# Last output tile of the expert layer computed, combined and stored in two column halves across two PSUM banks

A Trainium2 kernel in raw Bass, reviewed for correctness before it was run.

## The reference

~~~python
import numpy as np
import jax
import jax.numpy as jnp
def _softmax(x, axis=-1):
    return jax.nn.softmax(x, axis=axis)
def _gelu(x):
    return jax.nn.gelu(x, approximate=True)
def _silu(x):
    return jax.nn.silu(x)
def _sigmoid(x):
    return jax.nn.sigmoid(x)
def _layernorm(x, axis=-1, eps=1e-05):
    m = jnp.mean(x, axis=axis, keepdims=True)
    v = jnp.var(x, axis=axis, keepdims=True)
    return (x - m) / jnp.sqrt(v + eps)
def _scatter_add(tgt, idx, src, axis=0):
    return tgt.at[idx].add(src)
def _segment_sum(src, seg, n):
    return jax.ops.segment_sum(src, seg, n)
kernel_name = 'mk_adaln_ffn_d1_seqx_r4_50c2d7'
def setup_inputs(seed: int=0):
    np.random.seed(seed)
    _w = jnp.asarray
    def _rec_inputs():
        import jax
        import jax.numpy as jnp
        _rk = jax.random.key(seed)
        x = -1.394e-06 + 0.9999 * jax.random.normal(jax.random.fold_in(_rk, 1), (16, 256, 512), jnp.float32)
        _lenS = 256 - jax.random.randint(jax.random.fold_in(_rk, 7), (16,), 0, max(1, 256 // 4) + 1, jnp.int32)
        _lenS2 = 256 - jax.random.randint(jax.random.fold_in(_rk, 8), (16,), 0, max(1, 256 // 4) + 1, jnp.int32)
        cond_2048 = -0.00499425 + 1.0058 * jax.random.normal(jax.random.fold_in(_rk, 11), (16, 512), jnp.float32)
        return (x, cond_2048)
    x, cond_2048 = _rec_inputs()
    def _L0_cond_setup():
        import jax, jax.numpy as jnp
        import numpy as np
        B, T, D = (16, 128, 512)
        key = jax.random.key(seed)
        k0, k1, k2, k3 = jax.random.split(key, 4)
        scale = 1.0 / np.sqrt(D)
        return {'initial_state': jax.random.normal(k0, (B, D), jnp.float32), 'inputs': jax.random.normal(k1, (B, T, D), jnp.float32), 'W_ih': jax.random.normal(k2, (D, 3 * D), jnp.float32) * scale, 'W_hh': jax.random.normal(k3, (D, 3 * D), jnp.float32) * scale, 'b_ih': jnp.zeros((3 * D,), jnp.float32), 'b_hh': jnp.zeros((3 * D,), jnp.float32)}
    _L0_cond_all = _L0_cond_setup()
    _L0_cond_in = {k: v for k, v in _L0_cond_all.items() if k in ('W_ih', 'W_hh', 'b_ih', 'b_hh')}
    del _L0_cond_all
    def _L0_ffn_setup():
        import jax, jax.numpy as jnp
        import numpy as np
        NUM_EXPERTS = 16
        C = 1.0
        key = jax.random.key(seed)
        k1, k2, k3 = jax.random.split(key, 3)
        b, s, h = (4, 512, 512)
        return {'x': jax.random.normal(k1, (b, s, h), dtype=jnp.float32), 'router_w': jax.random.normal(k2, (h, NUM_EXPERTS), dtype=jnp.float32) * 0.02, 'router_b': jnp.zeros((NUM_EXPERTS,), dtype=jnp.float32), 'expert_w': jax.random.normal(k3, (h, h), dtype=jnp.float32) * 0.02, 'expert_b': jnp.zeros((h,), dtype=jnp.float32)}
    _L0_ffn_all = _L0_ffn_setup()
    _L0_ffn_in = {k: v for k, v in _L0_ffn_all.items() if k in ('router_w', 'router_b', 'expert_w', 'expert_b')}
    del _L0_ffn_all
    return {'x': x, 'cond_2048': cond_2048, 'L0_cond_W_ih': _L0_cond_in['W_ih'], 'L0_cond_W_hh': _L0_cond_in['W_hh'], 'L0_cond_b_ih': _L0_cond_in['b_ih'], 'L0_cond_b_hh': _L0_cond_in['b_hh'], 'L0_ffn_router_w': _L0_ffn_in['router_w'], 'L0_ffn_router_b': _L0_ffn_in['router_b'], 'L0_ffn_expert_w': _L0_ffn_in['expert_w'], 'L0_ffn_expert_b': _L0_ffn_in['expert_b']}
def reference(x, cond_2048, L0_cond_W_ih, L0_cond_W_hh, L0_cond_b_ih, L0_cond_b_hh, L0_ffn_router_w, L0_ffn_router_b, L0_ffn_expert_w, L0_ffn_expert_b):
    import jax
    import jax.numpy as jnp
    def _L0_cond_ref(initial_state, inputs, W_ih, W_hh, b_ih, b_hh):
        import jax, jax.numpy as jnp
        import numpy as np
        B, T, D = (16, 128, 512)
        def cell(h, x):
            gi = x @ W_ih + b_ih
            gh = h @ W_hh + b_hh
            i_r, i_z, i_n = jnp.split(gi, 3, axis=-1)
            h_r, h_z, h_n = jnp.split(gh, 3, axis=-1)
            r = jax.nn.sigmoid(i_r + h_r)
            z = jax.nn.sigmoid(i_z + h_z)
            n = jnp.tanh(i_n + r * h_n)
            h_new = (1.0 - z) * n + z * h
            return (h_new, h_new)
        xs = jnp.swapaxes(inputs, 0, 1)
        _, hs = jax.lax.scan(cell, initial_state, xs)
        return jnp.swapaxes(hs, 0, 1)
    def _L0_ffn_ref(x, router_w, router_b, expert_w, expert_b):
        import jax, jax.numpy as jnp
        import numpy as np
        NUM_EXPERTS = 16
        C = 1.0
        b, s, h = x.shape
        bs = b * s
        k = min(int(bs * C / NUM_EXPERTS), bs)
        xf = x.reshape(bs, h)
        logits = xf @ router_w + router_b
        S = jax.nn.softmax(logits, axis=-1)
        G, idx = jax.lax.top_k(S.T, k)
        tokens = xf[idx]
        out = jnp.einsum('ekh,hd->ekd', tokens, expert_w) + expert_b
        weighted = G[..., None] * out
        y = jnp.zeros((bs, h), dtype=x.dtype).at[idx.reshape(-1)].add(weighted.reshape(-1, h))
        return y.reshape(b, s, h)
    x = x + _L0_ffn_ref(_L0_cond_ref(cond_2048, x, L0_cond_W_ih, L0_cond_W_hh, L0_cond_b_ih, L0_cond_b_hh), L0_ffn_router_w, L0_ffn_router_b, L0_ffn_expert_w, L0_ffn_expert_b)
    return x
_drawn_inputs = setup_inputs
def setup_inputs(seed=0):
    import zlib
    import numpy as np
    out = dict(_drawn_inputs(seed))
    spreads = {'L0_cond_b_ih': (0.0, 0.8),
     'L0_cond_b_hh': (0.0, 0.8),
     'L0_ffn_router_b': (0.0, 0.8),
     'L0_ffn_expert_b': (0.0, 0.718)}
    factors = {'cond_2048': 8.0, 'L0_cond_W_hh': 4.561, 'L0_ffn_router_w': 3.627}
    for name, (base, spread) in spreads.items():
        noise = np.random.default_rng([zlib.crc32(name.encode()), seed]).standard_normal(out[name].shape)
        drawn = base * np.exp(spread * noise) if base else spread * noise
        out[name] = jnp.asarray(drawn.astype(out[name].dtype))
    for name, factor in factors.items():
        out[name] = (out[name] * factor).astype(out[name].dtype)
    return out
~~~

## The kernel before

This version passed the check below.

Parts that the change does not touch are left out, as marked.

~~~python
import concourse.bass as bass
from concourse import mybir
from contextlib import ExitStack
def gru_expert_choice_kernel(nc, x, cond, w_ih, w_hh, b_ih, b_hh, router_w, router_b, expert_w, expert_b, out):
    F32, F16, BF16, U16 = mybir.dt.float32, mybir.dt.float16, mybir.dt.bfloat16, mybir.dt.uint16
    ALU = mybir.AluOpType
    ACT = mybir.ActivationFunctionType
    AX = mybir.AxisListType
    B, T, D = x.shape
    NE = router_w.shape[1]
    P = 128
    Q = 32
    J = P // Q
    K = D // P
    KH = K // 2
    G = 3
    S = Q // B
    TT = P // B
    NT = T // TT
    NB = T // S
    CAP = (B * T) // NE
    NG = 4
    NI = P // NE
    QUAD = 4
    SEG = B * NG
    HC = KH * Q
    IN, R_, Z_, HN = 0, HC, 2 * HC, 3 * HC
    GC = 4 * HC
    PAIRS = 3
    GROUP = 2 * S
    GROUPS = T // GROUP
    UPPER_ROUNDS, LOWER_ROUNDS = 14 // 2, 16 // 2
    XS = 16
    SOFT_AT, EXP_AT = [4, 5, 6, 12, 13, 14, 15], 7
    PAD = P
    IN_LOOP = 12
    UNITS = K * 4
    FIRST = 18
    PORTIONS = [4, 3, 3, 3, 3]
    TURN = GROUP * len(PORTIONS)
    BANKS = 6
    LAST_UNITS, SOFTMAX_UNITS, ROUND_UNITS, SHORT_UNITS = [3, 6, 6, 6], 20, 10, 4
    EVACUATED = 9
    IN_PSUM = IN_LOOP + EVACUATED
    PSUM_PLACES = [0, 1, 2, 3, 4, 9, 14, 18, 22, 27, 31]
    stored_tiles, psum_tiles = iter(range(IN_PSUM)), iter(range(IN_PSUM, NT))
    OUT_ORDER = [next(psum_tiles if i in PSUM_PLACES else stored_tiles) for i in range(NT)]
    FFN_LOADS = (3 + NI + K) * 16
    X_DMAS = J * S * 16
    x_blocks = x.rearrange("b (n r j) (k i c) -> n i r b (j k) c", j=J, r=S, k=K, i=J)
    x_rows = x.rearrange("b (n t) d -> n b t d", t=TT)
    out_rows = out.rearrange("b (n t) d -> n b t d", t=TT)
    ctx = ExitStack()
    with ctx:
        def sb(name, shape, dt=F32):
            return ctx.enter_context(nc.sbuf_tensor(name, shape, dt))
        def pb(name, shape):
            return ctx.enter_context(nc.psum_tensor(name, shape, F32))
        def sem(name):
            return ctx.enter_context(nc.semaphore(name))
        whh = sb("whh", [P, K, G, D])
        wih = sb("wih", [P, K, 1 + G, D])
        we = sb("we", [P, K, D])
        wr = sb("wr", [P, 2, K, Q])
        be = sb("be", [P, D])
        br = sb("br", [P, 1])
        bias = sb("bias", [P, 2, GC])
        zeros = sb("zeros", [P, SEG])
        zeros16 = sb("zeros16", [P, D], BF16)
# ... lines 70 to 85 left out
        new_n = [sb(f"new_n{a}", [P, KH, B]) for a in range(2)]
        def tile(n):
            return tok[:, PAD + n * D:PAD + (n + 1) * D]
        x_first = tile(NT - 2)
# ... lines 90 to 94 left out
        xs = sb("xs", [P, XS, D])
        def xs_tile(n):
            late = n - XS
            if late < 0:
# ... lines 99 to 129 left out
        R = sb("R", [P, SEG], F16)
# ... lines 131 to 142 left out
        weight_ps = gates[1][1][:, 2 * SEG:2 * SEG + NG * NI]
        def bank(n):
            return ffn_ps if n < IN_LOOP else ffn_ring[(n - IN_LOOP) % BANKS]
        wih_loaded = [sem(f"wih_loaded{kc}") for kc in range(K)]
# ... lines 147 to 176 left out
        p1_copied = sem("p1_copied")
        p6_done = sem("p6_done")
        p6_copied = sem("p6_copied")
        p5_done = sem("p5_done")
        p5_taken = sem("p5_taken")
        p5_added = sem("p5_added")
        p7_done = sem("p7_done")
        p7_taken = sem("p7_taken")
        p7_added = sem("p7_added")
        gh_done = [sem(f"gh_done{a}") for a in range(2)]
        th_ready = [sem(f"th_ready{a}") for a in range(2)]
        u_ready = [sem(f"u_ready{a}") for a in range(2)]
        v_ready = [sem(f"v_ready{a}") for a in range(2)]
        n_ready = [sem(f"n_ready{a}") for a in range(2)]
        zT_ready = [sem(f"zT_ready{a}") for a in range(2)]
        nT_ready = [sem(f"nT_ready{a}") for a in range(2)]
        new_n_ready = [sem(f"new_n_ready{a}") for a in range(2)]
        h_ready = [sem(f"h_ready{a}") for a in range(2)]
        half_h_ready = sem("half_h_ready")
        ffn_preset = sem("ffn_preset")
        ffn_done = sem("ffn_done")
        ffn_stored = sem("ffn_stored")
        log_done = sem("log_done")
        soft = sem("soft")
        log_taken = sem("log_taken")
        soft_exp = sem("soft_exp")
        shifted = sem("shifted")
        cand_ready = sem("cand_ready")
        cnt_own = sem("cnt_own")
        cnt_all = sem("cnt_all")
        thr_moved = sem("thr_moved")
        thr_turned = sem("thr_turned")
        key_ready = sem("key_ready")
        cnt_act = sem("cnt_act")
        reached_ready = sem("reached_ready")
        R_ready = sem("R_ready")
        R_summed = sem("R_summed")
        chosen_ready = sem("chosen_ready")
        weight_done = sem("weight_done")
        xs_loaded = [sem(f"xs_loaded{p}") for p in range(4)]
        out_ready = sem("out_ready")
        stored = sem("stored")
        ctx.enter_context(nc.allow_low_precision(reason="whole numbers of at most D, exact in float16"))
        block = ctx.enter_context(nc.Block())
        @block.sync
        def _(sp):
            def load_x(n):
                for i in range(J):
                    for r in range(S):
                        rows = slice(Q * i + B * r, Q * i + B * (r + 1))
                        sp.dma_start(x_in[rows, n % 2, :].rearrange("p (jk c) -> p jk c", c=Q),
                                     x_blocks[n, i, r]).then_inc(x_loaded[n % 2], 16)
            sp.dma_start(x_first, x_rows[0]).then_inc(first_loaded, 16)
            for kc in range(K):
                sp.dma_start(wih[:, kc, 1:, :].rearrange("p g d -> p (g d)"),
                             w_ih[kc * P:(kc + 1) * P, :]).then_inc(wih_loaded[kc], 16)
            for kc in range(K):
                sp.dma_start(whh[:, kc, :, :].rearrange("p g d -> p (g d)"),
                             w_hh[kc * P:(kc + 1) * P, :]).then_inc(whh_loaded[kc], 16)
            sp.wait_ge(whh_loaded[K - 1], 16)
            load_x(1)
            sp.wait_ge(start_zeroed, 2)
            for hi in range(2):
                sp.dma_start(wr[:, hi, :, hi * NE:(hi + 1) * NE],
                             router_w.rearrange("(k p) e -> p k e", p=P)).then_inc(ffn_w_loaded, 16)
            for i in range(NI):
                sp.dma_start(br[i * NE:(i + 1) * NE, :],
                             router_b.rearrange("(e o) -> e o", o=1)).then_inc(ffn_w_loaded, 16)
            sp.dma_start(be[:, :], expert_b.partition_broadcast(P)).then_inc(ffn_w_loaded, 16)
            def load_xs(n):
                sp.dma_start(xs_tile(n), x_rows[n]).then_inc(xs_loaded[n // 8], 16)
            for n in range(2, NT):
                if n >= 3:
                    sp.wait_ge(xT_ready, (n - 1) * K)
                load_x(n)
                if n == 2:
                    for k in range(K):
                        sp.wait_ge(h_ready[1], 4 + k)
                        sp.dma_start(we[:, k, :], expert_w[k * P:(k + 1) * P, :]).then_inc(ffn_w_loaded, 16)
                if n - 2 < XS:
                    load_xs(n - 2)
            sp.wait_ge(gh_done[1], T)
            for n in range(XS, NT):
                if n > XS:
                    sp.wait_ge(cnt_all, n - XS)
                load_xs(n)
            for i in range(0, NT, 2):
                sp.wait_ge(out_ready, i + 1)
                sp.dma_start(out_rows[OUT_ORDER[i]], tile(OUT_ORDER[i])).then_inc(stored, 16)
            sp.wait_ge(stored, NT * 16)
        @block.gpsimd
        def _(pool):
            step = 0
            def then_step(ins):
                nonlocal step
                step += 1
                ins.then_inc(masks_step, 1)
                pool.wait_ge(masks_step, step)
            def fill(out_, columns, p):
                return nc.gpsimd.affine_select(out=out_, in_=out_, pattern=[*[[0, c] for c in columns], [-1, NE]],
                                               compare_op=ALU.not_equal, fill=1.0, base=-p, channel_multiplier=1)
            nc.gpsimd.memset(ones, 1.0).then_inc(ones_ready, 1)
            then_step(nc.gpsimd.memset(ident, 0.0))
            nc.gpsimd.affine_select(out=ident, in_=ident, pattern=[[-1, P]], compare_op=ALU.not_equal, fill=1.0, base=0,
                                    channel_multiplier=1).then_inc(ident_ready, 1)
            nc.gpsimd.memset(tok[:, 0:PAD], 0.0).then_inc(pad_cleared, 1)
            then_step(nc.gpsimd.memset(same_expert[:, :], 0.0))
            then_step(nc.gpsimd.memset(before[:, :], 0.0))
            then_step(nc.gpsimd.memset(group_of[:, :], 1.0))
            for i in range(NI):
                then_step(fill(same_expert[:, :], [NI], NE * i))
# ... lines 288 to 300 left out
        def _(act):
            act.dma_start(bih[:, 0, :], b_ih.rearrange("(o g c) -> o g c", o=1, g=G)[:, 2]).then_inc(b_loaded, 16)
            act.dma_start(bih[:, 1:, :], b_ih.rearrange("(o g c) -> o g c", o=1, g=G)[:, 0:2]).then_inc(b_loaded, 16)
            act.dma_start(bhh, b_hh.rearrange("(o g c) -> o g c", o=1, g=G)).then_inc(b_loaded, 16)
            act.dma_start(h0, cond).then_inc(h0_loaded, 16)
            act.wait_ge(start_zeroed, 1)
            nc.scalar.activation(warm[:, 1:2], warm[:, 0:1], ACT.Tanh)
            def preset_bank(ps, a):
# ... lines 309 to 314 left out
            def copy_p1(g):
                act.wait_ge(p1_done, g)
                first, second = gates[2 * g % PAIRS]
                nc.scalar.activation(second[:, IN:HN], first[:, IN:HN], ACT.Copy).then_inc(p1_copied, 1)
            def copy_p6(g):
                third, fourth = gates[(2 * g + 1) % PAIRS]
                if g == 1:
                    act.wait_ge(bias_turned, 1)
                preset_bank(fourth, 1).then_inc(fourth_preset, 1)
                preset_hn(third, 0)
                act.wait_ge(p6_done, g)
                nc.scalar.activation(third[:, IN:HN], gates[2 * g % PAIRS][1][:, IN:HN], ACT.Copy).then_inc(p6_copied, 1)
            def take_p5(g):
                act.wait_ge(p5_done, g)
                nc.scalar.activation(p5[:, :], gates[(2 * g + 1) % PAIRS][1][:, IN:HN], ACT.Copy).then_inc(p5_taken, 1)
            def take_p7(g):
                act.wait_ge(p7_done, g)
                nc.scalar.activation(p7[:, :], gates[(2 * g + 1) % PAIRS][0][:, IN:HN], ACT.Copy).then_inc(p7_taken, 1)
            def tanh_rz(t, a):
                act.wait_ge(gh_done[a], t + 1)
                nc.scalar.activation(th[a][:, :, :].rearrange("p g c -> p (g c)"), gates[t // S % PAIRS][a][:, R_:HN], ACT.Tanh,
                                     scale=0.5).then_inc(th_ready[a], 1)
            def tanh_n(t, a):
                act.wait_ge(v_ready[a], t + 1)
                nc.scalar.activation(n_t[a][:, :], v[a][:, :], ACT.Tanh).then_inc(n_ready[a], 1)
            def preset_ffn(n):
                earlier = [m for m in range(min(n, IN_PSUM)) if bank(m) is bank(n)]
                if earlier:
                    act.wait_ge(ffn_stored, earlier[-1] + 1)
                nc.scalar.activation(bank(n)[:, :], be[:, :], ACT.Copy).then_inc(ffn_preset, 1)
            def store_ffn(n):
                act.wait_ge(ffn_done, n + 1)
                act.wait_ge(log_done, n // QUAD + 1)
                nc.scalar.activation(tile(n), bank(n)[:, :], ACT.Copy).then_inc(ffn_stored, 1)
            def exp_scores(g):
                act.wait_ge(shifted, g + 1)
                nc.scalar.activation(scores, scores, ACT.Exp).then_inc(soft_exp, 1)
            act.wait_ge(bias_summed, 1)
            for a in range(2):
                nc.scalar.activation(bias[:, a, :], gates[0][a][:, 0:GC], ACT.Copy).then_inc(bias_ready, 1)
            act.wait_ge(bias_ready, 2)
            for a in range(2):
                preset_bank(gates[1][a], a).then_inc(preset[a], 1)
            act.wait_ge(h0_ready, 1)
            begin_group(1)
            for t in range(T):
# ... lines 361 to 377 left out
                if t == FIRST - GROUP:
                    act.wait_ge(ffn_w_loaded, FFN_LOADS)
                    preset_ffn(0)
                n, portion = divmod(t - FIRST + GROUP, TURN)
# ... lines 382 to 389 left out
                    preset_ffn(IN_LOOP + 3)
                    store_ffn(IN_LOOP - 1)
                    preset_ffn(IN_LOOP + 4)
            preset_ffn(IN_LOOP + 5)
            exp_scores(NG - 1)
            def count_third(r, key):
                act.wait_ge(cand_ready, r)
                nc.scalar.activation(junk[2], key, ACT.Sign, bias=cand[:, 2:3],
                                     accum_out=cnt[:, 2:3]).then_inc(cnt_act, 1)
            for r in range(1, UPPER_ROUNDS + LOWER_ROUNDS + 1):
                if r == 1 or r == UPPER_ROUNDS + 1:
                    act.wait_ge(key_ready, NG if r == 1 else NG + 1)
                count_third(r, upper if r <= UPPER_ROUNDS else lower)
                if r % 2:
                    store_ffn(IN_LOOP + r // 2)
                else:
                    preset_ffn(IN_LOOP + BANKS + r // 2 - 1)
            preset_ffn(IN_LOOP + EVACUATED + BANKS - 2)
            store_ffn(IN_PSUM - 1)
            preset_ffn(IN_PSUM + BANKS - 1)
            for i in range(NT):
                if OUT_ORDER[i] >= IN_PSUM and OUT_ORDER[i] + BANKS < NT:
                    act.wait_ge(out_ready, i + 1)
                    preset_ffn(OUT_ORDER[i] + BANKS)
                if i % 2:
                    act.wait_ge(out_ready, i + 1)
                    act.dma_start(out_rows[OUT_ORDER[i]], tile(OUT_ORDER[i])).then_inc(stored, 16)
        @block.tensor
        def _(pe):
            def by_tile(w, kc, a):
                return w[:, kc, 0:G, a * HC * J:(a + 1) * HC * J].rearrange("p g (k j c) -> p j g k c", j=J, c=Q)
            def project(q, a, kc):
                for j in range(J):
                    mm = nc.tensor.matmul(gates[q][a][Q * j:Q * (j + 1), IN:HN].rearrange("b (g k c) -> b g k c", g=G, k=KH),
                                          xT[:, 0, kc, Q * q:Q * (q + 1)], by_tile(wih, kc, a)[:, j],
                                          start=False, stop=(kc == K - 1), skip_group_check=True)
                return mm
            def product(ps, rows, columns):
                for k in range(KH):
                    for j in range(J):
                        mm = nc.tensor.matmul(ps[Q * j:Q * (j + 1), IN:HN].rearrange("b (g k c) -> b g k c", g=G, k=KH),
                                              rows(k), columns(k, j), start=False, stop=(k == KH - 1), skip_group_check=True)
                return mm
            def part(half, a):
                return lambda k, j: by_tile(wih, half * KH + k, a)[:, j]
            def t3(k, j):
                return wih[:, 0:G, G, k * HC * J:(k + 1) * HC * J].rearrange("p g (k j c) -> p j g k c", j=J, c=Q)[:, j]
            def w_sum(i):
                return lambda k, j: w_sums[:, i, k, :, :].rearrange("p g (k j c) -> p j g k c", j=J, c=Q)[:, j]
            def x_part(g, block, half):
                n, first = g // 2, (g % 2 * 2 + block) * Q
                return lambda k: xT[:, n % 2, half * KH + k, first:first + Q]
# ... lines 442 to 472 left out
            def recurrent(t, a, kc):
# ... lines 474 to 484 left out
                if kc == K - 1:
                    mm.then_inc(gh_done[a], 1)
            def step(t):
                if t:
                    pe.wait_ge(h_ready[0], t)
                else:
                    pe.wait_ge(h0_ready, 1)
                if t == 0:
                    for kc in range(K):
                        pe.wait_ge(whh_loaded[kc], 16)
                        for a in range(2):
                            recurrent(t, a, kc)
                    return
                for kc in range(KH):
                    recurrent(t, 0, kc)
                if t % S == 1:
                    pe.wait_ge(v_ready[1], t)
                recurrent(t, 1, 0)
                pe.wait_ge(h_ready[1], t)
                for kc in range(KH, K):
                    recurrent(t, 0, kc)
                for kc in range(1, K):
                    recurrent(t, 1, kc)
            unit = 0
            def expert(units, widest=1):
                nonlocal unit
                last = min(unit + units, NT * UNITS)
                while unit < last:
                    n, kc, quarter = unit // UNITS, unit % UNITS // 4, unit % 4
                    width = widest if quarter == 0 and unit + widest <= last else 1
                    unit += width
                    cols = slice(quarter * P, (quarter + width) * P)
                    if kc == 0 and quarter == 0:
                        pe.wait_ge(ffn_preset, n + 1)
                    for j in range(J):
                        mm = nc.tensor.matmul(bank(n)[Q * j:Q * (j + 1), cols], tile(n)[:, kc * P + Q * j:kc * P + Q * (j + 1)],
                                              we[:, kc, cols], start=False, stop=(kc == K - 1), skip_group_check=True)
                    if kc == K - 1 and quarter + width == 4:
                        mm.then_inc(ffn_done, 1)
            def router(quad):
                g, hi = quad // 2, quad % 2
                if hi == 0 and g:
                    pe.wait_ge(log_taken, g)
                for kc in range(K):
                    if quad == NT // QUAD - 1 and kc % KH == 0:
                        pe.wait_ge(h_ready[kc // KH], T)
                    for j in range(J):
                        mm = nc.tensor.matmul(log_ps[Q * j:Q * (j + 1), g, :], wr[:, hi, kc, :],
                                              tile(quad * QUAD + j)[:, kc * P:(kc + 1) * P],
                                              start=False, stop=(kc == K - 1), skip_group_check=True)
                mm.then_inc(log_done, 1)
            def set_bits(ps):
                for j in range(J):
                    mm = nc.tensor.matmul(ps[Q * j:Q * (j + 1), :], zeros16[:, 0:Q], zeros16[:, :], start=True, stop=True,
                                          skip_group_check=True)
                return mm
            pe.wait_ge(zeros16_ready, 1)
            for ps in (ffn_ps, gates[2][0], gates[0][0], gates[0][1], gates[1][0], gates[1][1], gates[2][1],
                       log_ps[:, :, :].rearrange("p g c -> p (g c)")):
                set_bits(ps)
            pe.wait_ge(ident_ready, 1)
            pe.wait_ge(first_loaded, 16)
            for k in range(K):
                mm = nc.tensor.matmul(ffn_ps[:, k * P:(k + 1) * P], x_first[:, k * P:(k + 1) * P], ident,
                                      start=False, stop=True, skip_group_check=True)
            mm.then_inc(x_first_turned, 1)
            pe.wait_ge(h0_loaded, 16)
            for k in range(K):
                mm = nc.tensor.matmul(gates[2][0][:, k * B:(k + 1) * B], h0[:, k * P:(k + 1) * P], ident[0:B, 0:B],
                                      start=False, stop=True, skip_group_check=True)
            mm.then_inc(h0_turned, 1)
            pe.wait_ge(ones_ready, 1)
            pe.wait_ge(b_loaded, 3 * 16)
            for a in range(2):
                for b, first in ((bih, IN), (bhh, R_)):
                    for j in range(J):
                        mm = nc.tensor.matmul(gates[0][a][Q * j:Q * (j + 1), first:first + G * HC]
                                              .rearrange("b (g k c) -> b g k c", g=G, k=KH), ones,
                                              b[:, :, a * HC * J:(a + 1) * HC * J].rearrange("p g (k j c) -> p j g k c", j=J, c=Q)[:, j],
                                              start=False, stop=(b is bhh), skip_group_check=True)
            mm.then_inc(bias_summed, 1)
            pe.wait_ge(xT_ready, K)
            for q in range(2):
                for a in range(2):
                    pe.wait_ge(bias_ready if q == 0 else preset[a], a + 1 if q == 0 else 1)
                for kc in range(K):
                    pe.wait_ge(wih_turned, kc + 1)
                    for a in range(2):
                        mm = project(q, a, kc)
                    if q == 1 and kc == KH - 1:
                        mm.then_inc(plain_used, 1)
            pe.wait_ge(pad_cleared, 1)
            for t in range(T):
# ... lines 578 to 592 left out
            def sum_counts(own, third=None):
# ... lines 594 to 597 left out
                nc.tensor.matmul(cnt_ps[:, 0:c], same_expert[:, :], cnt[:, 0:c],
                                 start=True, stop=True).then_inc(cnt_all, 1)
            pe.wait_ge(masks_ready, 1)
            for r in range(1, UPPER_ROUNDS + 1):
                sum_counts(r, r)
                expert(ROUND_UNITS if r < UPPER_ROUNDS else SHORT_UNITS)
            sum_counts(UPPER_ROUNDS + 1)
            expert(ROUND_UNITS)
            for r in range(UPPER_ROUNDS + 2, UPPER_ROUNDS + LOWER_ROUNDS + 2):
                sum_counts(r, r - 1)
                expert(ROUND_UNITS if r < UPPER_ROUNDS + LOWER_ROUNDS + 1 else SHORT_UNITS)
            sum_counts(UPPER_ROUNDS + LOWER_ROUNDS + 2)
            expert(SHORT_UNITS)
            pe.wait_ge(R_ready, 1)
            nc.tensor.matmul(R_total_ps, same_expert[:, :], R[:, :], start=True, stop=True)
            nc.tensor.matmul(R_before_ps, before[:, :], R[:, :], start=True, stop=True).then_inc(R_summed, 1)
            expert(ROUND_UNITS + SHORT_UNITS)
            for g in range(NG):
                pe.wait_ge(chosen_ready, g + 1)
                mm = nc.tensor.matmul(weight_ps[:, g * NI:(g + 1) * NI], chosen[:, g * P:(g + 1) * P],
                                      group_of[:, :], start=True, stop=True, skip_group_check=True)
            mm.then_inc(weight_done, 1)
            expert(NT * UNITS, widest=4)
        @block.vector
        def _(dve):
            V = nc.vector
            V.memset(zeros16[:, :], 0.0).then_inc(zeros16_ready, 1)
            V.memset(warm[:, :], 0.0).then_inc(start_zeroed, 1)
            V.memset(wr[:, :, :, :], 0.0).then_inc(start_zeroed, 1)
            V.memset(zeros[:, :], 0.0)
            def turn_x(n, k):
                if k == 0:
                    dve.wait_ge(x_loaded[n % 2], (n + 1) // 2 * X_DMAS)
                V.transpose(xT[:, n % 2, k, :].rearrange("p (r j b) -> p j r b", r=S, j=J),
                            x_in[:, n % 2, :].rearrange("p (j k c) -> p k j c", j=J, k=K)[:, k]).then_inc(xT_ready, 1)
            def sum_x(n, i):
                by_part = xT[:, n % 2, :, :].rearrange("p (half k) (g block q) -> p half block k g q", half=2, g=2, block=2)
                a11, a21, a12, a22 = (by_part[:, half, block] for half in range(2) for block in range(2))
                s1, s2 = (xS[:, n % 2, c] for c in range(2))
                in0, in1, op = {1: (a21, a22, ALU.add), 2: (s1, a11, ALU.subtract), 3: (a11, a21, ALU.subtract),
                                4: (a12, s2, ALU.subtract)}[i]
                if i == 1:
                    dve.wait_ge(xT_ready, (n + 1) * K)
                if i == 2 or i == 4:
                    dve.wait_ge(xS_ready, n * 4 + i // 2)
                V.tensor_tensor(xS[:, n % 2, i - 1], in0, in1, op).then_inc(xS_ready, 1)
            def add_p5(g):
                dve.wait_ge(p5_taken, g)
                second = gates[2 * g % PAIRS][1]
                V.tensor_tensor(second[:, IN:HN], second[:, IN:HN], p5[:, :], ALU.add).then_inc(p5_added, 1)
            def add_p7(g):
                dve.wait_ge(p7_taken, g)
                fourth = gates[(2 * g + 1) % PAIRS][1]
                V.tensor_tensor(fourth[:, IN:HN], fourth[:, IN:HN], p7[:, :], ALU.add).then_inc(p7_added, 1)
            dve.wait_ge(x_first_turned, 1)
            for k in range(K):
# ... lines 654 to 657 left out
            dve.wait_ge(h0_ready, 1)
            V.tensor_scalar(half_h[:, :, :], h0_t.rearrange("p (k b) -> p k b", k=K), 0.5, None, ALU.mult).then_inc(half_h_ready, 1)
            for kc in range(K):
                dve.wait_ge(wih_loaded[kc], 16)
# ... lines 662 to 669 left out
            dve.wait_ge(w_summed, 1)
            V.tensor_tensor(w_sums[:, 0], T3, b11, ALU.add).then_inc(w_summed, 1)
            dve.wait_ge(w_summed, 2)
            V.tensor_tensor(w_sums[:, 1], b21, w_sums[:, 0], ALU.subtract).then_inc(w_summed, 1)
# ... lines 674 to 679 left out
            def step(t):
# ... lines 681 to 685 left out
                def take_r(a):
                    dve.wait_ge(th_ready[a], t + 1)
                    V.scalar_tensor_tensor(u[a][:, :], th[a][:, 0, :], 1.0, ps[a][:, HN:GC], ALU.add, ALU.mult).then_inc(u_ready[a], 1)
                def add_in(a):
                    dve.wait_ge(u_ready[a], t + 1)
                    V.scalar_tensor_tensor(v[a][:, :], u[a][:, :], 0.5, ps[a][:, IN:R_], ALU.mult, ALU.add).then_inc(v_ready[a], 1)
                def turn_z(a):
                    V.transpose(zT[a][:, :, :].rearrange("p k q -> p (k q)"), th[a][:, 1, :]).then_inc(zT_ready[a], 1)
# ... lines 694 to 700 left out
                def take_n(a):
                    dve.wait_ge(nT_ready[a], t + 1)
                    V.scalar_tensor_tensor(new_n[a][:, :, :], zT[a][:, :, rows], 1.0, nT[a][:, :, rows],
                                           ALU.subtract, ALU.mult).then_inc(new_n_ready[a], 1)
                def new_state(a):
                    dve.wait_ge(new_n_ready[a], t + 1)
                    V.scalar_tensor_tensor(by_chunk[:, chunks[a]], new_n[a][:, :, :], -0.5, z_h[a][:, :, :],
                                           ALU.mult, ALU.add).then_inc(h_ready[a], 1)
                take_r(0)
                add_in(0)
# ... lines 711 to 723 left out
                if t + 1 < T:
                    V.tensor_scalar(half_h[:, :, :], by_chunk, 0.5, None, ALU.mult).then_inc(half_h_ready, 1)
            chain = 0
            def mark(ins):
# ... lines 728 to 770 left out
            for t in range(T):
                n, tt = t // TT, t % TT
                step(t)
                if t == 2 * TT:
                    dve.wait_ge(ffn_w_loaded, FFN_LOADS)
                    V.tensor_scalar(log_ps[:, :, :], log_ps[:, :, :], br[:, 0:1], None, ALU.add).then_inc(log_biased, 1)
                at = tt - 2 if n == 0 else tt
                if n + 1 < NT and 0 <= at < 2:
# ... lines 779 to 793 left out
            for i in range(len(SOFT_AT)):
                soften(NG - 1, i)
            dve.wait_ge(key_ready, NG)
            def count(key):
                for c in range(2):
                    last = V.tensor_scalar(junk[c], key, cand[:, c:c + 1], None, ALU.is_ge, ALU.add,
                                           accum_out=cnt[:, c:c + 1])
                last.then_inc(cnt_own, 1)
            def prepare(thr_part, new, moved):
                V.tensor_scalar(thr_away[:, :], thr_part[:, :], -1.0, 0.5, ALU.mult, ALU.add).then_inc(thr_turned, 1)
                V.tensor_scalar(steps[:, 1 - new, :], steps[:, new, :], 0.25, None, ALU.mult)
                V.scalar_tensor_tensor(base[:, 0:2], steps[:, new, 0:2], 0.25, thr_part[:, :].broadcast_to([P, 2]),
# ... lines 806 to 813 left out
            def move(out_, thr_part, last_steps):
                V.scalar_tensor_tensor(out_, steps[:, last_steps, 3:4], n_reached[:, :], thr_part[:, :],
                                       ALU.mult, ALU.add).then_inc(thr_moved, 1)
            def refine(r, moved, thr_part, key, new, turned):
                reach(r, moved)
                V.scalar_tensor_tensor(cand[:, :], steps[:, 1 - new, 3:6], n_reached[:, :],
                                       base[:, :], ALU.mult, ALU.add).then_inc(cand_ready, 1)
                move(thr_part[:, :], thr_part, 1 - new)
                dve.wait_ge(cand_ready, moved + 2)
# ... lines 823 to 841 left out
            V.tensor_scalar(target[:, 2:3], cnt_ps[:, 0:1], -2.0, float(2 * CAP - B * T), ALU.mult, ALU.add)
            dve.wait_ge(key_ready, NG + 1)
            count(lower)
            prepare(thr_lower, 0, UPPER_ROUNDS)
            LOW = UPPER_ROUNDS + 2
# ... lines 847 to 849 left out
            ALL_ROUNDS = UPPER_ROUNDS + LOWER_ROUNDS
# ... lines 851 to 855 left out
            S_by_token = Sc.rearrange("p (g b t) -> p b g t", g=NG, b=B)
            V.tensor_scalar(above, Sc, thr[:, :], None, ALU.is_gt, ALU.add, accum_out=cnt[:, 0:1]).then_inc(cnt_own, 1)
            link(V.tensor_scalar(tie.rearrange(by_token, b=B, g=NG), S_by_token, thr[:, :], None, ALU.is_equal))
            V.tensor_reduce(R[:, :], tie.rearrange("p (s t) -> p s t", s=SEG), AX.X, ALU.add).then_inc(R_ready, 1)
            prefix_set = mark(V.tensor_tensor_scan(prefix, tie, zeros16[:, :], 0.0, ALU.add, ALU.add))
            dve.wait_ge(cnt_all, ALL_ROUNDS + 2)
# ... lines 862 to 866 left out
            mark(V.tensor_tensor(rank, prefix, tie, ALU.mult))
            dve.wait_ge(soft, others_set)
            scan_set = mark(V.tensor_tensor_scan(scan_b[:, :], others[:, :], zeros[:, :], 0.0, ALU.add, ALU.add))
            mark(V.scalar_tensor_tensor(above, Sc, thr[:, :], Sc, ALU.is_ge, ALU.mult))
            dve.wait_ge(soft, scan_set)
            link(V.tensor_tensor(offset[:, :], scan_b[:, :], others[:, :], ALU.subtract))
            link(V.scalar_tensor_tensor(offset[:, :], offset[:, :], need[:, :], R_before_ps,
                                        ALU.subtract, ALU.add))
            link(V.tensor_scalar(fit[:, :], offset[:, :], -1.0, 0.0, ALU.mult, ALU.max))
            link(V.tensor_tensor(prefix.rearrange("p (s t) -> p s t", s=SEG), rank.rearrange("p (s t) -> p s t", s=SEG),
                                 fit[:, :].unsqueeze(2).broadcast_to([P, SEG, TT]), ALU.is_le))
            fits = prefix.rearrange("p (b g t) -> p g b t", b=B, g=NG)
            for g in range(NG):
                cols = slice(g * P, (g + 1) * P)
                V.tensor_tensor(chosen[:, cols].rearrange("p (b t) -> p b t", b=B),
                                above[:, cols].rearrange("p (b t) -> p b t", b=B), fits[:, g],
                                ALU.mult).then_inc(chosen_ready, 1)
            dve.wait_ge(weight_done, 1)
            link(V.tensor_copy(weight[:, :, :], weight_ps.rearrange("p (g i) -> p g i", g=NG)))
            for p in range(4):
                dve.wait_ge(xs_loaded[p], 8 * 16)
            for n in OUT_ORDER:
                if n < IN_PSUM:
                    dve.wait_ge(ffn_stored, n + 1)
                else:
                    dve.wait_ge(ffn_done, n + 1)
                g, i = n // 8, 2 * (n % QUAD) + n // QUAD % 2
                V.scalar_tensor_tensor(tile(n), tile(n) if n < IN_PSUM else bank(n)[:, :], weight[:, g, i:i + 1],
                                       xs_tile(n),
                                       ALU.mult, ALU.add).then_inc(out_ready, 1)
_INS = ["x", "cond_2048", "L0_cond_W_ih", "L0_cond_W_hh", "L0_cond_b_ih", "L0_cond_b_hh", "L0_ffn_router_w",
        "L0_ffn_router_b", "L0_ffn_expert_w", "L0_ffn_expert_b"]
def kernel(**inputs):
    import numpy as _np
    import concourse.bacc as _bacc
    from concourse import mybir as _mybir
    from concourse.bass_utils import run_bass_kernel_spmd as _run
    nc = _bacc.Bacc("TRN2", target_bir_lowering=False, num_devices=1)
    arrays, args = {}, []
    for name in _INS:
        a = _np.ascontiguousarray(inputs[name])
        arrays[f"in_{name}"] = a
        args.append(nc.dram_tensor(f"in_{name}", a.shape, _mybir.dt.from_np(a.dtype), kind="ExternalInput").ap())
    shape = inputs["x"].shape
    args.append(nc.dram_tensor("out", shape, _mybir.dt.from_np(_np.dtype("float32")), kind="ExternalOutput").ap())
    gru_expert_choice_kernel(nc, *args)
    r = _run(nc, [arrays], core_ids=[0])
    return r.results[0]["out"]
~~~

## The change

The change shortens the tail of the kernel. The last token tile's expert product is split into two column halves, each accumulated in its own bank of the ring, so that VectorE can combine and a queue can store the first half while TensorE still computes the second. The combined halves are written over the residual input in `xs_tile(NT - 1)`, because `tile(NT - 1)` is still the stationary operand of the second half's matmuls. One more preset (number 32), a `last_done` semaphore and one more store complete the scheme.

~~~diff
--- before.py
+++ after.py
@@ -44,8 +44,9 @@
     IN_PSUM = IN_LOOP + EVACUATED
     PSUM_PLACES = [0, 1, 2, 3, 4, 9, 14, 18, 22, 27, 31]
     stored_tiles, psum_tiles = iter(range(IN_PSUM)), iter(range(IN_PSUM, NT))
     OUT_ORDER = [next(psum_tiles if i in PSUM_PLACES else stored_tiles) for i in range(NT)]
+    HALVES = [slice(0, D // 2), slice(D // 2, D)]
     FFN_LOADS = (3 + NI + K) * 16
     X_DMAS = J * S * 16
     x_blocks = x.rearrange("b (n r j) (k i c) -> n i r b (j k) c", j=J, r=S, k=K, i=J)
     x_rows = x.rearrange("b (n t) d -> n b t d", t=TT)
@@ -194,8 +195,9 @@
         h_ready = [sem(f"h_ready{a}") for a in range(2)]
         half_h_ready = sem("half_h_ready")
         ffn_preset = sem("ffn_preset")
         ffn_done = sem("ffn_done")
+        last_done = sem("last_done")
         ffn_stored = sem("ffn_stored")
         log_done = sem("log_done")
         soft = sem("soft")
         log_taken = sem("log_taken")
@@ -262,9 +264,11 @@
                 load_xs(n)
             for i in range(0, NT, 2):
                 sp.wait_ge(out_ready, i + 1)
                 sp.dma_start(out_rows[OUT_ORDER[i]], tile(OUT_ORDER[i])).then_inc(stored, 16)
-            sp.wait_ge(stored, NT * 16)
+            sp.wait_ge(out_ready, NT + 1)
+            sp.dma_start(out_rows[NT - 1][:, :, HALVES[1]], xs_tile(NT - 1)[:, HALVES[1]]).then_inc(stored, 16)
+            sp.wait_ge(stored, (NT + 1) * 16)
         @block.gpsimd
         def _(pool):
             step = 0
             def then_step(ins):
@@ -407,14 +411,17 @@
             preset_ffn(IN_LOOP + EVACUATED + BANKS - 2)
             store_ffn(IN_PSUM - 1)
             preset_ffn(IN_PSUM + BANKS - 1)
             for i in range(NT):
-                if OUT_ORDER[i] >= IN_PSUM and OUT_ORDER[i] + BANKS < NT:
+                if OUT_ORDER[i] >= IN_PSUM and OUT_ORDER[i] + BANKS < NT + 1:
                     act.wait_ge(out_ready, i + 1)
                     preset_ffn(OUT_ORDER[i] + BANKS)
                 if i % 2:
                     act.wait_ge(out_ready, i + 1)
-                    act.dma_start(out_rows[OUT_ORDER[i]], tile(OUT_ORDER[i])).then_inc(stored, 16)
+                    if i < NT - 1:
+                        act.dma_start(out_rows[OUT_ORDER[i]], tile(OUT_ORDER[i])).then_inc(stored, 16)
+                    else:
+                        act.dma_start(out_rows[i][:, :, HALVES[0]], xs_tile(i)[:, HALVES[0]]).then_inc(stored, 16)
         @block.tensor
         def _(pe):
             def by_tile(w, kc, a):
                 return w[:, kc, 0:G, a * HC * J:(a + 1) * HC * J].rearrange("p g (k j c) -> p j g k c", j=J, c=Q)
@@ -507,9 +514,9 @@
                     recurrent(t, 1, kc)
             unit = 0
             def expert(units, widest=1):
                 nonlocal unit
-                last = min(unit + units, NT * UNITS)
+                last = min(unit + units, (NT - 1) * UNITS)
                 while unit < last:
                     n, kc, quarter = unit // UNITS, unit % UNITS // 4, unit % 4
                     width = widest if quarter == 0 and unit + widest <= last else 1
                     unit += width
@@ -520,8 +527,17 @@
                         mm = nc.tensor.matmul(bank(n)[Q * j:Q * (j + 1), cols], tile(n)[:, kc * P + Q * j:kc * P + Q * (j + 1)],
                                               we[:, kc, cols], start=False, stop=(kc == K - 1), skip_group_check=True)
                     if kc == K - 1 and quarter + width == 4:
                         mm.then_inc(ffn_done, 1)
+            def last_tile():
+                n = NT - 1
+                for half, cols in enumerate(HALVES):
+                    pe.wait_ge(ffn_preset, n + half + 1)
+                    for kc in range(K):
+                        for j in range(J):
+                            mm = nc.tensor.matmul(bank(n + half)[Q * j:Q * (j + 1), cols], tile(n)[:, kc * P + Q * j:kc * P + Q * (j + 1)],
+                                                  we[:, kc, cols], start=False, stop=(kc == K - 1), skip_group_check=True)
+                    mm.then_inc(last_done, 1)
             def router(quad):
                 g, hi = quad // 2, quad % 2
                 if hi == 0 and g:
                     pe.wait_ge(log_taken, g)
@@ -617,8 +633,9 @@
                 mm = nc.tensor.matmul(weight_ps[:, g * NI:(g + 1) * NI], chosen[:, g * P:(g + 1) * P],
                                       group_of[:, :], start=True, stop=True, skip_group_check=True)
             mm.then_inc(weight_done, 1)
             expert(NT * UNITS, widest=4)
+            last_tile()
         @block.vector
         def _(dve):
             V = nc.vector
             V.memset(zeros16[:, :], 0.0).then_inc(zeros16_ready, 1)
@@ -884,17 +901,21 @@
             dve.wait_ge(weight_done, 1)
             link(V.tensor_copy(weight[:, :, :], weight_ps.rearrange("p (g i) -> p g i", g=NG)))
             for p in range(4):
                 dve.wait_ge(xs_loaded[p], 8 * 16)
-            for n in OUT_ORDER:
+            for n in OUT_ORDER[:NT - 1]:
                 if n < IN_PSUM:
                     dve.wait_ge(ffn_stored, n + 1)
                 else:
                     dve.wait_ge(ffn_done, n + 1)
                 g, i = n // 8, 2 * (n % QUAD) + n // QUAD % 2
                 V.scalar_tensor_tensor(tile(n), tile(n) if n < IN_PSUM else bank(n)[:, :], weight[:, g, i:i + 1],
                                        xs_tile(n),
                                        ALU.mult, ALU.add).then_inc(out_ready, 1)
+            for half, cols in enumerate(HALVES):
+                dve.wait_ge(last_done, half + 1)
+                V.scalar_tensor_tensor(xs_tile(NT - 1)[:, cols], bank(NT - 1 + half)[:, cols], weight[:, NG - 1, NI - 1:NI],
+                                       xs_tile(NT - 1)[:, cols], ALU.mult, ALU.add).then_inc(out_ready, 1)
 _INS = ["x", "cond_2048", "L0_cond_W_ih", "L0_cond_W_hh", "L0_cond_b_ih", "L0_cond_b_hh", "L0_ffn_router_w",
         "L0_ffn_router_b", "L0_ffn_expert_w", "L0_ffn_expert_b"]
 def kernel(**inputs):
     import numpy as _np
~~~

## The check

The check is the build for the chip, then a run in the instruction-level simulator with its race detector on. The run must end, and the outputs must be finite and agree with the reference within bounds. The ways it can end:

A. it passes
B. a data race: two accesses to the same memory (SBUF, PSUM or DRAM) that nothing orders, a PSUM bank conflict among them
C. a semaphore race: a wait that different increments can meet, or an increment or clear that is not ordered with a wait and can change what the wait sees
D. deadlock or hang: instructions wait on each other for ever, whether the build finds the cycle, the simulator stops, or the run times out
E. NaN or inf turns up in an output or on the way
F. wrong values: finite, but they differ from the reference by more than the check allows
G. a read of memory that was never written or still holds another tile's data, or an access out of bounds
H. the build refuses the kernel: no space, an operand or instruction that the hardware rules do not allow, or a check of the builder such as low-precision accumulation
I. the chip stops the program with an error

## The review, before the run

Numbers used: NT = 32, UNITS = 16, IN_LOOP = 12, IN_PSUM = 21, BANKS = 6. `PSUM_PLACES` puts tiles 21 to 31 at places 0, 1, 2, 3, 4, 9, 14, 18, 22, 27, 31, so `OUT_ORDER[31]` is 31 and `OUT_ORDER[:NT - 1]` drops exactly that tile.

**PSUM banks.** `bank(31)` is ring slot 1, last used by tile 25. `bank(32)` is ring slot 2, last used by tile 26.
- In `preset_ffn(32)`, `earlier` only finds tiles 14 and 20 and waits `ffn_stored` 21. That alone would not protect tile 26.
- The guard is the loop before it. At i = 9, `OUT_ORDER[9]` is 26 and 26 + 6 < 33, so ACT runs `act.wait_ge(out_ready, 10)` first. The tenth `out_ready` is VectorE's read of tile 26.
- Tile 25 is at i = 4, so preset 31 waits `out_ready` 5. Tile 27 gives 33 < 33, which is false, so there is no extra preset.
- While VectorE reads slot 1, TensorE writes slot 2, so there is no bank conflict.

**Preset counts.** Presets run in order 0 to 26, then 27 to 31 at i = 0 to 4, then 32 at i = 9. `pe.wait_ge(ffn_preset, n + half + 1)` asks for 32 and 33, which are exactly presets 31 and 32.

**Written bits.** Both slots had all 512 columns set by `set_bits` and by earlier tiles. The trailing `start=True` products go to `weight_ps` in `gates[1][1]`. Slot 2 already carried tile 26 correctly, and `start=False` adds onto the new preset.

**Done counts.** `expert` now stops at 496 units, so `ffn_done` ends at 31. VectorE's largest wait on it is tile 30's, at 31. `last_done` is raised once per half by the last matmul, after all kc and j, and is awaited at 1 and 2. It has one producer and increasing waits.

**Overwrites.** `tile(31)` is no longer written, so half 1's matmuls can read it while half 0 is combined. `xs_tile(31)` is written in place after `xs_loaded[3]` reached 128. Its input and output are the same elements. The ACT store reads columns 0 to 255 while VectorE may write 256 to 511, which are disjoint bytes.

**Output counts.** `out_ready` gets 31 + 2 = 33. ACT at i = 31 waits 32, which is half 0. SP waits 33, which is half 1. Stores are 16 on SP, 16 on ACT and 1 extra, so 33 × 16 = 528 equals `(NT + 1) * 16`. As the Trainium skill page "DMA: Bandwidth & Descriptors" says, only the full count proves landing, and the only wait on `stored` is for the full total.

**Deadlock.** Tile 30 needs `out_ready` 4, half 0 needs 5, and half 1 needs 10. The first ten places need only tiles 21 to 26 and stored tiles 0 to 3, all computed before `last_tile`. There is no cycle.

**Weight index.** For n = 31, g = 3 and i = 2·3 + 7 % 2 = 7, which matches `weight[:, NG - 1, NI - 1:NI]`.

**Shapes.** Each matmul output is 32 × 256 fp32, inside one bank. The destination `out_rows[31][:, :, HALVES[h]]` is [16, 8, 256] against a [128, 256] source. The full-width stores already pair [16, 8, 512] with [128, 512]. The last dimension stays contiguous, and the two halves are disjoint in DRAM.

**Least trust.** The late branch of `xs_tile` is not shown. `xs_tile(31)` must be a plain [P, 512] view, and its memory must have no other late user. It is loaded with one row per partition and was already the residual operand of the last combine, so both hold unless something unusual is hidden there. A second, smaller doubt is whether the race detector treats the interleaved DRAM halves exactly. The existing `out_rows` stores already interleave across batches without complaint.

Chances: A 91, B 3, C 1, D 1, E 0.5, F 1.5, G 0.5, H 1.3, I 0.2.

Forecast: A

## The result

The version passed the check. It also gave the right result on a Trainium2 chip.

## An earlier try

An earlier version of this change gave wrong values:

~~~text
output 0 (16, 256, 512): relative error 2.862e-01 (under 2e-2 is asked for); farthest at (11, 254, 296): 24.57581329345703 for -3.9695701599121094
~~~

From that version to this one:

~~~diff
--- before.py
+++ after.py
@@ -260,19 +260,19 @@
             sp.wait_ge(gh_done[1], T)
             for n in range(XS, NT):
                 if n > XS:
                     sp.wait_ge(cnt_all, n - XS)
                 load_xs(n)
             for i in range(0, NT, 2):
                 sp.wait_ge(out_ready, i + 1)
                 sp.dma_start(out_rows[OUT_ORDER[i]], tile(OUT_ORDER[i])).then_inc(stored, 16)
             sp.wait_ge(out_ready, NT + 1)
-            sp.dma_start(out_rows[NT - 1][:, :, HALVES[1]], tile(NT - 1)[:, HALVES[1]]).then_inc(stored, 16)
+            sp.dma_start(out_rows[NT - 1][:, :, HALVES[1]], xs_tile(NT - 1)[:, HALVES[1]]).then_inc(stored, 16)
             sp.wait_ge(stored, (NT + 1) * 16)
         @block.gpsimd
         def _(pool):
             step = 0
             def then_step(ins):
                 nonlocal step
                 step += 1
                 ins.then_inc(masks_step, 1)
                 pool.wait_ge(masks_step, step)
~~~

## Which parts matter

Each of these was run through the same check:

- the change without its part at lines 411 to 416 (from `if OUT_ORDER[i] >= IN_PSUM and OUT_ORDER[i] + BANKS < NT:`) of the kernel before: deadlocked ("DeadlockException: Deadlock detected! / simulate(): machine quiescent with 41 timeline(s) still parked — deadlock: /   core 0 I-18565: parked on DeviceAcquire { device: Engine { engine: PE, component: WAIT_STAGE }, role: OTHER, parts: DeviceParts { mask: 65535, mode: 0 } }")
- the change without its part at lines 524 to 621 (from `def router(quad):`) of the kernel before: deadlocked ("DeadlockException: Deadlock detected! / simulate(): machine quiescent with 7 timeline(s) still parked — deadlock: /   core 0 I-27223: parked on SemWait { wait: SyncWait { sync_type: semaphore, id: 169, ant_name: Some("last_done"), wait_mode: sem_ge_imm, wait_value: Some(1), wait_reg: None }, receive_overhead_ns: 7 }")

## Why

NT is 32, BANKS is 6 and IN_PSUM is 21. Tile 31 is the last entry of `OUT_ORDER`, so `OUT_ORDER[:NT - 1]` leaves out exactly that tile, and the code after that loop handles it as two halves.

**Where the result lives.** VectorE combines each half into `xs_tile(NT - 1)[:, cols]`. The first half cannot safely go to `tile(NT - 1)`, because the matmuls of the second half may still read it as stationary operand; the second half is sent to `xs_tile` as well. Both stores must therefore read `xs_tile`.

The earlier try decides this. Its only difference was that SP stored `tile(NT - 1)[:, HALVES[1]]`. The farthest element was (11, 254, 296): token 254 lies in tile 31, which covers tokens 248 to 255, and column 296 lies in the second half. DRAM got the matmul operand where the combined output belonged. That wrong read was ordered and finite, so only the values showed it.

**The extra preset.** `last_tile` waits on `ffn_preset` at 32 and then at 33. Presets 0 to 26 come before ACT's final loop, 27 to 31 at places 0 to 4, and preset 32 at place 9. The bound `< NT + 1` admits 26 + 6 = 32 and refuses 27 + 6 = 33.

In the run with this ACT part left out, ACT's program ends after 32 presets. TensorE passes the wait for 32, finishes the first half and reaches the wait for 33, which no remaining instruction can meet. VectorE then waits for `last_done` at 2, and SP, after its loop, for `out_ready` at 33. The tool line names TensorE's wait stage and no semaphore, so the link to `ffn_preset` comes from this count.

**Reuse of the bank.** `bank(32)` is ring slot 2, which tile 26 used before. Inside `preset_ffn(32)` the search covers only tiles below IN_PSUM and asks only for `ffn_stored` 21. What protects tile 26 is `act.wait_ge(out_ready, i + 1)` at place 9: the tenth increment is VectorE's combine of tile 26. Slot 1 is protected the same way at place 4, after tile 25. Presetting 32 without that wait could overwrite tile 26 before it is read (not run).

**Two banks for the halves.** VectorE may read slot 1 while TensorE fills slot 2. The Trainium skill page "PSUM — Partial Sum Buffer" says that two engines on the same bank and quadrant at once collide even at disjoint columns. Keeping both halves in `bank(NT - 1)` without further ordering would risk that (not run).

**Done counts.** `expert` stops at 31 tiles, so `ffn_done` ends at 31, which tile 30 needs. In the run without `last_tile` and its call, VectorE finishes the 31 earlier combines and then reaches its wait for `last_done` at 1. TensorE's program, ending with `expert`, has nothing left that raises it. The tool names that wait and that value. ACT's last store and SP's last store wait behind it for `out_ready` at 32 and 33.

**Stores.** SP's loop gives 16, ACT 16 and the extra half one. Those 33 stores match `(NT + 1) * 16`.

**Not settled.** The run without the ACT part also restored the full store of `tile(31)`, but the run hung before its outputs could be compared, so that edit was not judged alone. The definition of `ffn_ring` and the late branch of `xs_tile` are not printed; only the passing runs vouch for them. No timing is shown, so whether the tail became shorter is open.

## On a chip

The version gave the right result on a Trainium2 chip, so the simulator pass was confirmed there, though neither the number of runs nor the timing is shown. One overlap that the hardware would not forgive in a shared bank and quadrant is VectorE reading while TensorE writes. The code gives the halves different ring slots, as the PSUM skill page advises.

## The review in hindsight

The forecast was right. The deciding step was the one on `preset_ffn(32)`: the review saw that its own `earlier` search "would not protect tile 26" and found the wait that does, `out_ready` 10 at place 9. The deadlock of the first partial run agrees with the need for a 33rd preset, and the second run names the wait for `last_done` at 1; neither run shows the second `last_done` increment.

There is one real gap. The review never compared the source of SP's final store with the destination of the combine. Under "Overwrites" it names only the ACT store, and under "Shapes" it speaks of "a [128, 256] source" without saying which buffer. That store was the single line the earlier try had wrong. Reading `xs_tile(NT - 1)[:, HALVES[1]]` beside VectorE's destination would have closed it.

A smaller gap is the argument on written bits. The review places the trailing `start=True` products in `gates[1][1]`, but does not show that this bank is not ring slot 2. The ring's definition is left out, and the passing run supports the conclusion.

## What to carry to other kernels

When a result moves to another buffer, pair every store's source with the instruction that writes the result. In the earlier try one store still named the old buffer, and only the comparison of values showed it. When work is split and takes an extra preset or done signal, recount each semaphore's total against its last wait, since both runs with a producer part left out ended in deadlock. When a ring slot gains another user, find the wait that covers its immediately previous user, which may stand outside the helper that refills it.
